# A change to a kernel

A Trainium2 kernel in raw Bass. Each change is traced through the code before it is run; then its result is given, and at the end why.

## The inputs

From the reference program:

~~~python
kernel_name = 'mk_adaln_ffn_d4_seqx_r8_621cd3'
~~~

The reference program's inputs, by name, type and shape:

~~~text
x: float32 [4, 256, 256]
fside_BxSxS_0: float32 [4, 256, 256]
cond_512: float32 [4, 64]
L0_cond_w: float32 [256]
L0_cond_u: float32 [256]
L0_ffn_gate_weight: float32 [128, 256]
L0_ffn_gate_up_proj: float32 [48, 192, 256]
L0_ffn_down_proj: float32 [48, 256, 96]
L0_ffn_old_to_new: int32 [128]
L1_cond_w: float32 [256]
L1_cond_u: float32 [256]
L1_ffn_router_w: float32 [8, 256]
L1_ffn_wg: float32 [8, 256, 176]
L1_ffn_wu: float32 [8, 256, 176]
L1_ffn_wd: float32 [8, 176, 256]
L1_ffn_sg: float32 [256, 352]
L1_ffn_su: float32 [256, 352]
L1_ffn_sd: float32 [352, 256]
L2_cond_w: float32 [256]
L2_cond_u: float32 [256]
L2_ffn_gate_w: float32 [14, 256]
L2_ffn_cls_w: float32 [14, 256]
L2_ffn_extra_scale: float32 [14]
L2_ffn_extra_bias: float32 [14]
L2_ffn_wg: float32 [14, 176, 256]
L2_ffn_wu: float32 [14, 176, 256]
L2_ffn_wd: float32 [14, 256, 176]
L2_ffn_sg: float32 [352, 256]
L2_ffn_su: float32 [352, 256]
L2_ffn_sd: float32 [256, 352]
L3_cond_w: float32 [256]
L3_cond_u: float32 [256]
L3_ffn_gate_weight: float32 [16, 256]
L3_ffn_fc_up_blocks_scale: float32 [16, 16, 128]
L3_ffn_fc_up_global_scale: float32 [1]
L3_ffn_fc_down_blocks_scale: float32 [16, 8, 256]
L3_ffn_fc_down_global_scale: float32 [1]
L3_ffn_fc_up_qweights: int32 [16, 256, 128]
L3_ffn_fc_down_qweights: int32 [16, 128, 256]
~~~

## The kernel

This version passes the check below. Parts that the changes do not touch are left out, as marked.

~~~python
from contextlib import ExitStack
import concourse.bass as bass
from concourse import mybir
P = 128
NB, NT, C = 4, 256, 256
TOK = NB * NT
KT = C // P
HALF = TOK // 2
TT = TOK // P
TH = TT // 2
NL = 4
TD = 64
# ... lines 13 to 27 left out
NE = [0, E1, E2, E3]
NP = [0, 1, 1, 2]
GS = [0] + [P // k for k in NP[1:]]
BK = [0] + [-(-(2 * TOK // GS[l] + NE[l] - 1) // NP[l]) for l in range(1, NL)]
B0 = [sum(BK[:l]) for l in range(NL)]
# ... lines 33 to 46 left out
BM, GM = max(BK), max(k * n for k, n in zip(NP, BK))
# ... lines 48 to 52 left out
assert Q0[2] + QN[2] == NL * UNITS and 4 * QN[1] <= BK[1] and 4 * QN[2] <= BK[2]
assert sum(DQ) == E3 and 2 * DQ[1] <= BK[1] and 2 * DQ[2] <= BK[2]
# ... lines 55 to 66 left out
def wait(eng, sem, value):
    if not isinstance(value, int) or value > 0:
        eng.wait_ge(sem, value)
# ... lines 70 to 73 left out
def build(nc, xT, fT, cond, wu, o2n_row, o2n_col, gwT, rconst, gscale, wglu, wq, s_up, s_down, sel3,
          ident, tri, iota, out):
    with ExitStack() as ctx:
# ... lines 77 to 215 left out
        r_ps = ctx.enter_context(nc.psum_tensor("r_ps", [P, 512], F32))
# ... lines 217 to 235 left out
        xs_turned, xs_ready, bu_done, ba_ready, bh_ready, bd_done, o_ready = (
            sem("xs_turned"), sem("xs_ready"), sem("bu_done"), sem("ba_ready"), sem("bh_ready"),
            sem("bd_done"), sem("o_ready"))
        bt_done, bht_ready, idxg_ready = sem("bt_done"), sem("bht_ready"), sem("idxg_ready")
# ... lines 240 to 288 left out
        def _(sp):
            def load_group(g):
                s = g % 2
                wait(sp, u0_done, 2 * (g - 1))
# ... lines 293 to 296 left out
                wait(sp, d0_done, BG * (g - 1))
# ... lines 298 to 333 left out
            def load_shared(layer):
                first = NE[layer] * I1
                wait(sp, shd_done, NSH * (layer - 1))
# ... lines 337 to 353 left out
            def load_up2():
                sp.wait_ge(bd_done, B0[2])
# ... lines 356 to 360 left out
            def load_parts():
# ... lines 362 to 364 left out
                for t in range(NP[3] * BK[3]):
                    w = t % WB
                    if t >= WB:
                        sp.wait_ge(bd_done, B0[3] + (t - WB) // NP[3] + 1)
# ... lines 369 to 371 left out
            def load_q(e):
                s = e % 2
                wait(sp, w3o_ready, e - 1)
# ... lines 375 to 392 left out
            for layer in range(1, NL):
# ... lines 394 to 409 left out
                for w in range(OB):
                    sp.wait_ge(y_out[w], 16 * len(range(w, B0[layer] + BK[layer], OB)))
# ... lines 412 to 423 left out
        def _(pe):
# ... lines 425 to 447 left out
            def wkv_sums(o):
# ... lines 449 to 453 left out
                wait(pe, ratio_ready, o - 1)
# ... lines 455 to 473 left out
            def turn_c(layer, hf):
                wait(pe, ctok_ready, 4 * layer + 2 * hf)
# ... lines 476 to 509 left out
            def turn_x(g, b):
                j = g * BG + b
                pe.wait_ge(xg_in[j % XG], 16 * (j // XG + 1))
                wait(pe, xT_ready, j)
# ... lines 514 to 517 left out
            def up0(g, pair):
# ... lines 519 to 523 left out
                wait(pe, hT_ready, 2 * g + pair)
# ... lines 525 to 533 left out
            def down0(g):
# ... lines 535 to 537 left out
                for b in range(BG):
                    if b == 0:
                        wait(pe, o_lo_ready, BG * g - 1)
                    if b == 2:
                        wait(pe, o_lo_ready, BG * g)
                    for e in range(EG):
                        mm = pe.matmul(g_ps[e * AG:(e + 1) * AG, b // 2, b % 2 * C:(b % 2 + 1) * C],
                                       hT[:, s, e, b * AG:(b + 1) * AG], wdn[:, s, e, :],
                                       start=True, stop=True, skip_group_check=True)
                    mm.then_inc(d0_done, 1)
            def combine(g, b, hf):
                if hf == 0:
                    pe.wait_ge(o_lo_ready, g * BG + b + 1)
                    pe.wait_ge(P1_ready, g * BG + b + 1)
                first, last = g == b == 0, g == NGR - 1 and b == BG - 1
                for m in range(KT):
                    for n, o in enumerate((o_hi, o_lo)):
                        mm = pe.matmul(y_ps[:, m, hf, :], o[:, b, m * P:(m + 1) * P],
                                       P1[:, b, hf * HALF:(hf + 1) * HALF], start=first and n == 0,
                                       stop=last and n == 1, skip_group_check=True)
                return mm
            def combined(g, b):
                for hf in range(2):
                    mm = combine(g, b, hf)
                mm.then_inc(comb_done, 1)
            POS = 224
            LIST = POS + (TT + 1) * E3
            assert LIST + 2 * BM <= 512
            def positions2(layer):
                n = NE[layer]
                pe.wait_ge(chosen2, layer)
                pe.matmul(r_ps[:, POS:POS + TT * n], tri16[:, :], sel2[:, 0:TT * n],
                          start=True, stop=False, skip_group_check=True)
                for d in range(1, TT + 1):
                    mm = pe.matmul(r_ps[:, POS + d * n:POS + (TT + 1) * n], ones16[:, :],
                                   sel2[:, 0:(TT + 1 - d) * n], start=False, stop=d == TT,
                                   skip_group_check=True)
                mm.then_inc(pos2_done, 1)
            def lists2(layer):
                n = BK[layer]
                pe.wait_ge(AB2_ready, layer)
                for ij in range(2 * TT):
                    mm = pe.matmul(r_ps[:, LIST:LIST + 2 * n].rearrange("p (v k) -> p v k", v=2), A2[:, ij // 2, :, ij % 2],
                                   B2[:, :, ij // 2, 0:n, ij % 2], start=ij == 0, stop=ij == 2 * TT - 1,
                                   skip_group_check=True)
                mm.then_inc(lists2_done, 1)
            def shared_gate(layer, k):
                j, hf = k // 2, k % 2
                n, m, tok = NSH * (layer - 1) + k, SHW[k // 2], slice(hf * HALF, (hf + 1) * HALF)
                if k == 0:
                    pe.wait_ge(wsh_in, 16 * SHQ[layer])
                    wait(pe, sha_ready, n)
                elif k == 2:
                    pe.wait_ge(sha_ready, n - 1)
                elif k == SHEAD:
                    pe.wait_ge(bh_ready, B0[layer] + BK[layer])
                elif k > SHEAD:
                    pe.wait_ge(sha_ready, n)
                for kt in range(KT):
                    mm = pe.matmul(bank_gate(k)[0:m, :], wsu[:, kt, j * P:j * P + m], cnd[:, kt, tok],
                                   start=kt == 0, stop=kt == KT - 1, skip_group_check=True)
                mm.then_inc(shg_done, 1)
            def shared_up(layer, k):
                j, hf = k // 2, k % 2
                n, m, tok = NSH * (layer - 1) + k, SHW[k // 2], slice(hf * HALF, (hf + 1) * HALF)
                if k == 1:
                    pe.wait_ge(ctok_ready, 4 * layer + 4)
                elif k > SHEAD:
                    pe.wait_ge(shh_ready, n)
                for kt in range(KT):
                    mm = pe.matmul(bank_up(k)[0:m, :], wsu[:, KT + kt, j * P:j * P + m], cnd[:, kt, tok],
                                   start=kt == 0, stop=kt == KT - 1, skip_group_check=True)
                mm.then_inc(shu_done, 1)
            def shared_down(layer, k):
                j, hf = k // 2, k % 2
                m = SHW[j]
                pe.wait_ge(shh_ready, NSH * (layer - 1) + k + 1)
                for c in range(KT):
                    mm = pe.matmul(y_ps[:, c, hf, :], wsd[0:m, j, c * P:(c + 1) * P], h_sh[0:m, k % 3, :],
                                   start=j == 0, stop=False, skip_group_check=True)
                mm.then_inc(shd_done, 1)
            def bank2(n):
                return u_ps if n % 2 == 0 else g_ps[:, 0, :]
# ... lines 621 to 628 stand in the diff
                mm.then_inc(xs_turned, 1)
            def block_up(layer, b, e):
# ... lines 631 to 637 stand in the diff
                        pe.wait_ge(down_in[layer], 16 * (2 * KT if layer == 1 else 2))
                    if b < 2:
                        pe.wait_ge(shh_ready, NSH * (layer - 1) + SHEAD)
                    cols = wU[layer][:, :, bass.ds(e * I1, I1)].rearrange("p (q k) n -> p k q n", k=KT)
                    for kt in range(KT):
                        mm = pe.matmul(bank2(n)[:, 0:2 * I1].rearrange("p (q n) -> p q n", q=2), xT_s[:, s, kt, :],
                                       cols[:, kt, :, :], start=kt == 0, stop=kt == KT - 1, skip_group_check=True)
                else:
                    t = NP[3] * b
                    for g in range(NP[3]):
                        pe.wait_ge(w_in[(t + g) % WB], 16 * ((t + g) // WB + 1))
                    for kt in range(KT):
                        for g in range(NP[3]):
                            part = slice(g * GS[3], (g + 1) * GS[3])
                            mm = pe.matmul(bank2(n)[part, 0:P], xT_s[:, s, kt, part],
                                           w3r[:, (t + g) % WB, kt * P:(kt + 1) * P],
                                           start=kt == 0, stop=kt == KT - 1, skip_group_check=True)
                mm.then_inc(bu_done, 1)
# ... lines 656 to 663 stand in the diff
                                          h_s[:, n % 2, h * IH:(h + 1) * IH], ident_s[:, :])
                else:
                    mm = pe.transpose(r_ps[:, KT * P:(KT + 1) * P], h_s[:, n % 2, 0:P], ident_s[:, :])
                mm.then_inc(bt_done, 1)
# ... lines 668 to 674 stand in the diff
                    own = wD[layer][:, bass.ds(e * 2 * C, 2 * C)]
                    for h in range(2):
                        mm = pe.matmul(dst, hT_s[0:IH, s, h, :], own[:, h * C:(h + 1) * C], start=h == 0, stop=h == 1,
                                       skip_group_check=True)
                else:
                    for g in range(NP[3]):
                        part = slice(g * GS[3], (g + 1) * GS[3])
                        mm = pe.matmul(dst[part, :], hT_s[:, s, 0, part], w3r[:, (NP[3] * b + g) % WB, C:2 * C],
                                       start=True, stop=True, skip_group_check=True)
                mm.then_inc(bd_done, 1)
            def expert(layer, b):
                if layer == 3 or b >= BK[layer]:
                    return None
                if b == 0:
                    pe.wait_ge(be_ready, layer)
                return pe.value_load(be[b:b + 1, 0:1], min_val=0, max_val=NE[layer] - 1)
            def final(layer, hf):
                for i in range(TT)[of_half(hf)]:
                    o = i % TH * P
                    pe.wait_ge(yw_ready, TT * (layer - 1) + i + 1)
                    for m in range(KT):
                        mm = pe.matmul(y_ps[:, m, hf, o:o + P], ysb[:, i, m * P:(m + 1) * P], ident_s[:, :],
                                       start=layer == 3 and i % TH == 0, stop=i % TH == TH - 1,
                                       skip_group_check=True)
                mm.then_inc(fin_done, 1)
            pe.wait_ge(in_rc, 6 * 16)
            pe.wait_ge(minus_ready, 1)
            wkv_sums(0)
            wkv_sums(1)
            renumber_gate()
            wkv_sums(2)
            wkv_sums(3)
            logits0(0)
            turn_c(0, 0)
            wkv_sums(4)
            wkv_sums(5)
            positions(0)
            wkv_sums(6)
            wkv_sums(7)
            logits0(1)
            turn_c(0, 1)
            positions(1)
            lists(0)
            lists(1)
            swap_rows()
            for b in range(BG):
                turn_x(0, b)
            for g in range(NGR):
                for b in range(BG):
                    if g + 1 < NGR:
                        turn_x(g + 1, b)
                    if b < 2:
                        up0(g, b)
                    else:
                        down0(g)
                    if g:
                        combined(g - 1, b)
            for hf in range(2):
                for b in range(BG):
                    mm = combine(NGR - 1, b, hf)
                mm.then_inc(y0_done, 1)
            for layer in range(1, NL):
                shared = layer < 3
                for hf in range(2):
                    logits(layer, hf)
                for hf in range(2):
                    turn_c(layer, hf)
                if shared:
                    shared_gate(layer, 0)
                positions2(layer)
                if shared:
                    shared_up(layer, 0)
                    shared_gate(layer, 1)
                    shared_up(layer, 1)
                    shared_gate(layer, 2)
                lists2(layer)
                if shared:
                    shared_up(layer, 2)
                    for k in range(SHEAD):
                        shared_down(layer, k)
                block_turn(layer, 0)
                before, this, after = None, None, expert(layer, 0)
                block_turn(layer, 1)
                block_up(layer, 0, after)
                for b in range(BK[layer]):
                    before, this, after = this, after, expert(layer, b + 1)
                    if b + 2 < BK[layer]:
                        block_turn(layer, b + 2)
                    if b + 1 < BK[layer]:
                        block_up(layer, b + 1, after)
                    turn_h(layer, b)
                    if b:
                        block_down(layer, b - 1, before)
                block_down(layer, BK[layer] - 1, this)
                if shared:
                    for k in range(SHEAD, NSH):
                        shared_gate(layer, k)
                        shared_up(layer, k)
                        if k > SHEAD:
                            shared_down(layer, k - 1)
                final(layer, 0)
                if shared:
                    shared_down(layer, NSH - 1)
                final(layer, 1)
        @block.scalar
        def _(act):
            def sigmoid_x(layer, hf):
                for m in range(KT):
                    if layer:
                        act.wait_ge(x_ready, 4 * (layer - 1) + 2 * hf + m + 1)
                    elif hf == m == 0:
                        act.wait_ge(in_x, 16)
                    act.activation(blk(cnd, hf, m), blk(x, hf, m), ACT.Sigmoid).then_inc(sig_ready, 1)
            def route_exp(hf):
                act.wait_ge(shifted, hf + 1)
                act.activation(ex0[:, of_half(hf), :], lg0[:, of_half(hf), :], ACT.Exp).then_inc(exp0_ready, 1)
            def route_rows(hf):
                act.wait_ge(chosen0, hf + 1)
                act.activation(V[:, hf, 0, :, :], sel16[:, of_half(hf), :], ACT.Copy, scale=row1[:, 0:1])
                for i in range(TH):
                    ins = act.activation(V[:, hf, 1, i, :], sel16[:, hf * TH + i, :], ACT.Copy,
                                         scale=float(P * (hf * TH + i)))
                ins.then_inc(V_ready, 1)
            def store_c(layer, hf):
                for n in range(TH // 2):
                    act.wait_ge(ctok_turned, 4 * layer + 2 * hf + n + 1)
                    i = hf * TH + 2 * n
                    dst = (ctok2 if layer else ctok)[:, i:i + 2, :]
                    act.activation(dst, g_ps[:, n, :].rearrange("p (i c) -> p i c", c=C), ACT.Copy
                                   ).then_inc(ctok_ready, 1)
            def scores_sigmoid(layer):
                act.wait_ge(logits_ready, layer)
                scores = r_ps[:, 0:TT * 2 * E2].rearrange("p (i e) -> p i e", i=TT)
                act.activation(lg[:, :, E2:2 * E2], scores[:, :, E2:2 * E2], ACT.Sigmoid).then_inc(rexp, 1)
            def table_of(function):
                act.activation(scrap[:, :], tf[:, 0:1], function)
            def router_exp(layer):
                n = 2 * E3 if layer == 3 else NE[layer]
                act.wait_ge(lgt, layer)
                act.activation(ex[:, :, 0:n], lg[:, :, 0:n], ACT.Exp).then_inc(rexp, 1)
            def shared_silu(layer, k):
                n, m = NSH * (layer - 1) + k, SHW[k // 2]
                act.wait_ge(shg_done, n + 1)
                wait(act, shh_ready, n - 2)
                act.activation(act_sh[0:m, k % 3, :], bank_gate(k)[0:m, :], ACT.Silu).then_inc(sha_ready, 1)
            def bank2(n):
                return u_ps if n % 2 == 0 else g_ps[:, 0, :]
# ... lines 822 to 834 stand in the diff
                    act.activation(a_s[:, n % 2, 0:I3], bank2(n)[:, 0:I3], ACT.Relu, scale=gsc[:, 0:1]
                                   ).then_inc(ba_ready, 1)
# ... lines 837 to 843 stand in the diff
            def block_out(layer, b):
                n = B0[layer] + b
                act.wait_ge(bd_done, n + 1)
                wait(act, y_out[n % OB], 16 * (n // OB))
                act.activation(o_s[:, n % OB, :], g_ps[:, 1, n % 2 * C:(n % 2 + 1) * C], ACT.Copy,
                               scale=gsc[:, 1:2] if layer == 3 else 1.0).then_inc(o_ready, 1)
            def weigh_first(layer, i):
                if i % TH == 0:
                    act.wait_ge(y_in[i // TH], 16 * layer)
                if i == 0:
                    act.wait_ge(gk_ready, layer)
                act.activation(ysb[:, i, 0:C], ysb[:, i, 0:C], ACT.Copy, scale=gk[:, 0, i:i + 1]
                               ).then_inc(y0w_ready, 1)
            def exp_uk(layer):
                for kt in range(KT):
                    q = RL[layer] + kt * NB
                    e = R[:, q:q + NB, :]
                    if 2 * layer + kt < 5:
                        act.wait_ge(uk_more, 2 * layer + kt - 1)
                        ins = act.activation(e, e, ACT.Exp)
                    else:
                        ins = act.activation(e, fs[:, kt * NB:(kt + 1) * NB, :], ACT.Exp, bias=wus[:, layer, 1, kt:kt + 1])
                ins.then_inc(euk_ready, 1)
            def scale0(o):
                act.wait_ge(ratio_ready, o + 1)
                q = UNIT0[o]
                act.activation(unit(R, q), unit(R, q), ACT.Copy, scale=oscale[:, q:q + 1]).then_inc(R0_ready, 1)
            def move_x(g, b):
                j = g * BG + b
                act.wait_ge(xg_turned, j + 1)
                if b == 0:
                    wait(act, u0_done, 2 * (g - 1))
                act.activation(xT_g[:, g % 2, :, :, b * AG:(b + 1) * AG],
                               r_ps[:, 0:KT * P].rearrange("p (k a e) -> p k e a", k=KT, e=EG), ACT.Copy
                               ).then_inc(xT_ready, 1)
            def silu0(g, pair):
                act.wait_ge(u0_done, 2 * g + pair + 1)
                wait(act, hT_ready, 2 * g + pair - 1)
                bank = u_ps[0:I0, 0:4 * CAP].rearrange("p (e q n) -> p e q n", e=2, q=2)
                act.activation(a0[:, pair, :, :], bank[:, :, 0, :], ACT.Silu).then_inc(a0_ready, 1)
            def out_hi(g, b):
                j = g * BG + b
                act.wait_ge(d0_done, j + 2 if b == 0 else j + 1)
                wait(act, comb_done, j - BG + 1)
                act.activation(o_hi[:, b, :], g_ps[:, b // 2, b % 2 * C:(b % 2 + 1) * C], ACT.Copy,
                               scale=gate0[:, j:j + 1]).then_inc(o_hi_ready, 1)
            act.wait_ge(in_wu, 16)
            act.activation(wexp[:, :, :], wus[:, :, 0, :], ACT.Exp).then_inc(act_done, 1)
            act.wait_ge(act_done, 1)
            act.activation(wexp[:, :, :], wexp[:, :, :], ACT.Exp, scale=-1.0).then_inc(wexp_ready, 1)
            act.wait_ge(tf_ready, 1)
            act.activation(tf[:, :], tfs[:, :], ACT.Exp, scale=-1.0).then_inc(tf_ready, 1)
            for hf in range(2):
                act.wait_ge(kmin_ready, hf + 1)
                act.activation(batches(ek, hf), batches(ek, hf), ACT.Exp).then_inc(ek_ready, 1)
                act.wait_ge(uk_ready, hf + 1)
                act.activation(batches(R, hf), batches(R, hf), ACT.Exp).then_inc(euk_ready, 1)
            for hf in range(2):
                sigmoid_x(0, hf)
            act.wait_ge(in_rc, 6 * 16)
            act.activation(swap[:, :].rearrange("p (e a) -> p e a", e=EG),
                           ident_s[:, :].rearrange("p (a e) -> p e a", e=EG), ACT.Copy).then_inc(swap_ready, 1)
            scale0(0)
            act.wait_ge(gwt_done, 1)
            act.activation(gwn[:, :], r_ps[:, 0:C], ACT.Copy).then_inc(gwn_ready, 1)
            act.wait_ge(gwp_done, 1)
            act.activation(gwp[:, :, :].rearrange("p k e -> p (k e)"), u_ps[:, 0:KT * KEPT], ACT.Copy
                           ).then_inc(gwp_ready, 1)
            for o in range(1, UNITS // 2):
                scale0(o)
            for hf in range(2):
                store_c(0, hf)
                route_exp(hf)
                route_rows(hf)
                if hf == 0:
                    for o in range(UNITS // 2, UNITS):
                        scale0(o)
            for layer in range(1, NL):
                exp_uk(layer)
            for b in range(BG):
# ... lines 924 to 933 left out
            for layer in range(1, NL):
# ... lines 935 to 953 left out
                for b in range(BK[layer]):
                    if b + 2 < BK[layer]:
                        block_move(layer, b + 2)
                    if b + 1 < BK[layer]:
# ... lines 958 to 961 left out
                block_out(layer, BK[layer] - 1)
# ... lines 963 to 970 left out
        def _(dve):
# ... lines 972 to 1025 left out
            def scans0(o):
                wait(dve, ratio_ready, o - 1)
# ... lines 1028 to 1140 left out
            def slots(layer):
                n, k = NE[layer], BK[layer]
# ... lines 1143 to 1159 left out
            def slot_tables(layer):
                k = BK[layer]
# ... lines 1162 to 1175 left out
            def read_lists2(layer):
                k = BK[layer]
# ... lines 1178 to 1187 left out
            def shared_product(layer, k):
# ... lines 1189 to 1191 left out
                wait(dve, shd_done, n - 2)
                dve.tensor_tensor(h_sh[0:m, k % 3, :], act_sh[0:m, k % 3, :], bank_up(k)[0:m, :], ALU.mult
                                  ).then_inc(shh_ready, 1)
            def block_hidden(layer, b):
                n = B0[layer] + b
                wait(dve, bt_done, n - 1)
                bank = u_ps if n % 2 == 0 else g_ps[:, 0, :]
                dve.wait_ge(ba_ready, n + 1)
                if layer < 3:
                    dve.tensor_tensor(h_s[:, n % 2, :], a_s[:, n % 2, :], bank[:, I1:2 * I1], ALU.mult
                                      ).then_inc(bh_ready, 1)
                else:
                    a = a_s[:, n % 2, 0:P]
                    dve.tensor_tensor(h_s[:, n % 2, 0:P], a, a, ALU.mult).then_inc(bh_ready, 1)
# ... lines 1206 to 1211 left out
            def unpack(e):
                s = e % 2
                dve.wait_ge(q_in[s], 16 * (2 + KT) * (e // 2 + 1))
                wait(dve, w3_in[s], 16 * (e // 2))
# ... lines 1216 to 1282 left out
            def route_places(hf):
                wait(dve, lists_done, hf)
# ... lines 1285 to 1319 left out
            def place_tokens(g, b):
                j = g * BG + b
                wait(dve, comb_done, j - BG + 1)
                dve.tensor_scalar(P1[:, b, :], iota_tok[:, :], tokf[:, j:j + 1], None, ALU.is_equal
                                  ).then_inc(P1_ready, 1)
            def hidden0(g, pair):
                dve.wait_ge(a0_ready, 2 * g + pair + 1)
                wait(dve, d0_done, BG * (g - 1))
# ... lines 1328 to 1416 left out
            for layer in range(1, NL):
# ... lines 1418 to 1430 left out
                for b in range(BK[layer]):
# ... lines 1432 to 1455 left out
        def _(pool):
# ... lines 1457 to 1470 left out
            def euk_v(o):
                if o == UNITS // 2:
                    pool.wait_ge(euk_ready, 2)
                wait(pool, num_ready, o - 1)
# ... lines 1475 to 1485 left out
            def gather(g, b):
                j = g * BG + b
                wait(pool, xg_turned, j - XG + 1)
# ... lines 1489 to 1516 left out
            def gather2(layer, b):
                n = B0[layer] + b
                wait(pool, xs_turned, n - XB + 1)
# ... lines 1520 to 1522 left out
            def scatter2(layer, b):
                n = B0[layer] + b
# ... lines 1525 to 1527 left out
            for layer in range(1, NL):
# ... lines 1529 to 1532 left out
                for b in range(BK[layer]):
                    if b and b + XB - 1 < BK[layer]:
# ... lines 1535 to 1539 left out
                scatter2(layer, BK[layer] - 1)
# ... lines 1541 to 1613 left out
~~~

## The check

Each version is built for the chip and then run in the instruction-level simulator with its race detector on. The run must end, and the outputs must be finite and agree with the reference within bounds. A version can fail by a data race, a semaphore race, a deadlock, NaN or inf, wrong values, a read of memory that it has not written, or a refusal by the build. The simulator fills memory that was never written with NaN and refuses most reads of bytes that still belong to an earlier tile. The race detector takes semaphore waits and drains, with what follows from them, as order. Queue order serves between TensorE's matmuls and transposes, except in the row-tile case below; on another engine it does not order a compute instruction's write after an earlier compute instruction's read, whatever the distance. It also counts as data races, when nothing orders them, two engines on one PSUM bank and 32-partition quadrant, reads included; two matmuls from different row tiles of one tiling mode into one bank and quadrant; and two Pool instructions in which different Q7 cores both read or both write the same 16 partitions, the cores being counted from each operand's start partition. A wait on an engine's compute instruction covers its earlier compute instructions. Most reads of SBUF or PSUM bytes last written under another tensor's name are refused, padding included.

## Change 1, to the kernel above

~~~diff
--- before.py
+++ after.py
@@ -621,8 +621,10 @@
             def block_turn(layer, b):
                 n = B0[layer] + b
                 pe.wait_ge(xs_in[n % XB], 16 * (n // XB + 1))
-                wait(pe, xs_ready, n)
-                wait(pe, bht_ready, min(n - 2, B0[layer] + BK[layer]) if b >= 2 else B0[layer])
+                if b < 2:
+                    wait(pe, xs_ready, n)
+                else:
+                    wait(pe, bht_ready, n - 2)
                 for kt in range(KT):
                     mm = pe.transpose(r_ps[:, kt * P:(kt + 1) * P], xs[:, n % XB, kt * P:(kt + 1) * P],
                                       ident_s[:, :])
@@ -631,7 +633,6 @@
                 n = B0[layer] + b
                 s = n % 2
                 pe.wait_ge(xs_ready, n + 1)
-                wait(pe, bh_ready, n - 1)
                 if layer < 3:
                     if b == 0:
                         pe.wait_ge(up_in, 16 * (2 * KT if layer == 1 else 4 * KT + 1))
@@ -656,8 +657,10 @@
             def turn_h(layer, b):
                 n = B0[layer] + b
                 pe.wait_ge(bh_ready, n + 1)
-                pe.wait_ge(xs_ready, min(n + 3, B0[layer] + BK[layer]))
-                wait(pe, bht_ready, n)
+                if b + 2 < BK[layer]:
+                    pe.wait_ge(xs_ready, n + 3)
+                else:
+                    wait(pe, bht_ready, n)
                 if layer < 3:
                     for h in range(2):
                         mm = pe.transpose(r_ps[0:IH, (KT + h) * P:(KT + h + 1) * P],
@@ -668,7 +671,8 @@
             def block_down(layer, b, e):
                 n = B0[layer] + b
                 s = n % 2
-                pe.wait_ge(bht_ready, n + 1)
+                if b == BK[layer] - 1:
+                    pe.wait_ge(bht_ready, n + 1)
                 wait(pe, o_ready, n)
                 dst = g_ps[:, 1, s * C:(s + 1) * C]
                 if layer < 3:
@@ -822,13 +826,11 @@
             def block_move(layer, b):
                 n = B0[layer] + b
                 act.wait_ge(xs_turned, n + 1)
-                wait(act, bu_done, n - 1)
                 act.activation(xT_s[:, n % 2, :, :].rearrange("p k n -> p (k n)"), r_ps[:, 0:KT * P], ACT.Copy
                                ).then_inc(xs_ready, 1)
             def block_act(layer, b):
                 n = B0[layer] + b
                 act.wait_ge(bu_done, n + 1)
-                wait(act, bh_ready, n - 1)
                 if layer < 3:
                     act.activation(a_s[:, n % 2, 0:I1], bank2(n)[:, 0:I1], ACT.Silu).then_inc(ba_ready, 1)
                 else:
@@ -837,7 +839,6 @@
             def move_h(layer, b):
                 n = B0[layer] + b
                 act.wait_ge(bt_done, n + 1)
-                wait(act, bd_done, n - 1)
                 m, k = (IH, 2) if layer < 3 else (P, 1)
                 act.activation(hT_s[0:m, n % 2, 0:k, :].rearrange("p h n -> p (h n)"),
                                r_ps[0:m, KT * P:(KT + k) * P], ACT.Copy).then_inc(bht_ready, 1)
~~~

### Trace

1. Hunks in order.
 - `block_turn`: for b < 2 it keeps only `xs_ready >= n`; for b >= 2 it keeps only `bht_ready >= n-2`. It touches `r_ps[:, 0:256]`.
 - `block_up`: drops `bh_ready >= n-1`. It touches `u_ps` / `g_ps[:, 0]`.
 - `turn_h`: waits `xs_ready >= n+3` when b+2 < BK, else `bht_ready >= n`. It touches `r_ps` columns from 256.
 - `block_down`: `bht_ready >= n+1` stays only for the last block. It touches `hT_s` and `g_ps[:, 1]`.
 - `block_move` drops `bu_done >= n-1` (`xT_s`), `block_act` drops `bh_ready >= n-1` (`a_s`), and `move_h` drops `bd_done >= n-1` (`hT_s`).

2. Queue orders. PE per layer: turn(0), turn(1), up(0), then per b: turn(b+2), up(b+1), turn_h(b), down(b-1), and finally down(BK-1). On ACT the visible loop starts with `block_move(layer, b + 2)`; lines 958 to 961 are left out. The block waits there fit block_act(b+1), move_h(b), block_out(b-1), with moves 0 and 1 and act 0 ahead of the loop. BK is large: 2*1024/128 = 16, plus NE-1, so b = 2 exists; B0[1] = BK[0] = 0.

3. `block_up`: what orders up(n) after the DVE read of the same bank by hidden(n-2)? up(b+1) is issued after turn_h(b-1), which has `pe.wait_ge(bh_ready, n + 1)` with n of block b-1. For n=5 that is turn_h(3) waiting `bh_ready >= 4`, exactly the removed n-1. For up(0) of a layer, the previous layer's last turn_h waited `bh_ready >= B0`. The removed wait was redundant.

4. `turn_h`, middle trip b=5 in layer 1: `xs_ready >= 8` means move(7). On ACT, move(7) is in iteration 5, after move_h(4), so the bank reads by move_h(4) are covered. Tail b = BK-2: `bht_ready >= n` is move_h(BK-3), and move(BK-1) belongs to that same ACT iteration, ahead of it. First trip b=0: `xs_ready >= B0+3` covers moves 0, 1 and 2. Both arms hold under the assumed order.

5. `block_down`: down(b-1) reads `hT_s` written by move_h(b-1). It follows turn_h(b), whose `xs_ready >= n+3` is move(b+2), after move_h(b-1) on ACT. In the tail, turn_h(b) waits `bht_ready >= n`, which is move_h(b-1) itself. The last block keeps its own wait. This is covered.

6. `block_move(n)` overwrites `xT_s[n%2]`, last read by up(n-2). `xs_turned >= n+1` is turn(n), issued after up(n-2): turn(2) follows up(0). MATMULs complete in program order (the Trainium skill, TensorE page), so the wait carries up(n-2) too. Across layers, turn(B0) is after all earlier ups.
 `block_act(n)`: `bu_done >= n+1` is up(n), which is behind turn_h(n-2) and its wait on `bh_ready >= n-1`. Closed.
 `move_h(n)`: `bt_done >= n+1` is turn_h(n), issued after down(n-2). Closed.

7. `block_turn`, b >= 2, steady case. turn(n) overwrites `r_ps[:, 0:256]`, last read by move(n-1). Is `bht_ready >= n-2` enough? For b=5 in layer 1 it asks for value 3, move_h(2). ACT iteration 2 is move(4), act(3), move_h(2), so move(4) = n-1 precedes it. That covers the steady case.

8. `block_turn`, the first such trip, b=2. n = B0+2, so the wait is `bht_ready >= B0[layer]`. In layer 1 that is value 0, and `wait` emits nothing for values not above 0. In layers 2 and 3 it asks only for the previous layer's last move_h. The needed event is move(layer, 1), `xs_ready >= B0+2`, which the removed line `wait(pe, xs_ready, n)` gave.
 Does any other PE wait before turn(2) give it? turn(1) waited `xs_ready >= B0+1`. up(0) has `pe.wait_ge(xs_ready, n + 1)`, again B0+1, which is move(0) only. The value B0+2 is first asked for by up(1), issued after turn(2).

9. Indirect routes to move(1). move(1) waits `xs_turned >= B0+2`, so it can start only after turn(1).
 - up(0) waits `shh_ready` for SHEAD head units; shared_down of those heads already waited for them before turn(0), so these increments predate move(1).
 - `up_in`, `down_in`, `w_in` and `be_ready` are loads and tables. The printed load guards wait on `bd_done` and shared counts, none of which can lie between move(1) and turn(2).
 - `xs_in` for block 2: gather2 waits `xs_turned >= n-XB+1`, a PE count. Its other lines are partly left out. If it were behind scatter2(0), it would need `o_ready`, which needs down(0), issued after turn(2), and the passing version would stall; so no such route is present.
 - expert(layer, 1) is a read of `be` on PE, with no ACT wait.
 Nothing orders them.

10. The collision in numbers, layer 1: after turn(1) completes, `xs_turned` is 2. ACT starts move(1), reading `r_ps[:, 0:256]` on all four quadrants. PE needs only up(0)'s waits and the long prefetched `xs_in` of block 2, then transposes into `r_ps[:, 0:128]`. That is the same bytes and the same bank and quadrants, a PE write against an ACT read. The Trainium skill (PSUM page) says to guard by bank × quadrant, and that colliding readers can get wrong data. It is also a plain write-after-read with no order.

11. `block_turn`, b < 2: the dropped `bht_ready >= B0` matters for move_h of the previous layer's last block. down(BK-1) of that layer kept `bht_ready >= n+1` = B0 of the new layer, so this one is covered. turn(1) has `xs_ready >= B0+1`, move(0). Fine.

12. Weighing: seven removals are covered by neighbouring waits, but turn(2) in every layer loses its only order after move(1). The detector works from waits, so the fault does not depend on luck in timing. No cyclic wait was found, since waits were mainly removed, and no semaphore clear changes. Wrong values could follow, but the unordered pair should be reported first. The forecast is a data race on `r_ps` between PE `block_turn(1, 2)` and ACT `block_move(1, 1)`.

Verdict before the run: it fails with a data race (chance of passing: 4 in 100).

### Result

The version failed with a data race.

~~~text
PsumBankConflict: PSUM bank conflict (core 0): PE WRITE(r_ps) and the earlier Activation READ(r_ps) both use PSUM bank 7, partitions 0-31, and nothing orders them: the earlier instruction is Activation instruction #155 and engine PE is only synchronized with Activation instructions through #154.
Prior Instruction I-5982 : ACT Activation wait:S[xs_turned]>=2 out=[dt.float32@xT_s_set+256:[[512, 128], [1, 256]]] in=[dt.float32@r_ps_set:[[512, 128], [1, 256]], 0, 1, 0] func=ActivationFunctionType.Copy  update:S[xs_ready]++1
Current Instruction I-2380 :  PE Matmult wait:S[xs_in2]>=16 out=[dt.float32@r_ps_set:[[512, 128], [1, 128]]] in=[dt.float32@ident_s_set:[[128, 128], [1, 128]], dt.float32@xs_set+512:[[1536, 128], [1, 128]]] start_tensor_calc=True stop_tensor_calc=True is_transpose=True tile_size=(128, 128) tile_position=(0, 0) 
~~~

## Trying a fix

Steps 8 to 10 found it: `S[xs_turned]>=2` into `xT_s_set+256` marks the ACT read as `block_move(1, 1)`; `S[xs_in2]>=16` marks the PE write as `block_turn(1, 2)`. The repair must supply `xs_ready >= B0[layer] + 2` before `block_turn(layer, 2)`.

~~~diff
--- before.py
+++ after.py
@@ -622,5 +622,5 @@
                 n = B0[layer] + b
                 pe.wait_ge(xs_in[n % XB], 16 * (n // XB + 1))
-                if b < 2:
+                if b < 3:
                     wait(pe, xs_ready, n)
                 else:
~~~

Turn 2 of each layer now waits for moves 0 and 1. Its lost `bht_ready >= B0[layer]` is already given by the previous layer's last `block_down`. From b = 3, `move_h(b - 3)` likely follows `block_move(b - 1)` in the partly left-out ACT loop. `block_move(layer, 1)` needs only earlier PE work, so no cycle appears. The remaining risk is another dropped wait whose cover rests on left-out lines; the recount finds none, so passing is likely. Chance of passing: 92 in 100.

The patched version passed the check.

The pass confirms the added order between move 1 and turn 2, with the rest of the change kept; no hunk was tested alone, and the patched version was not run on a chip. The patch cures the fault. It gives up only the `bht_ready` form of the wait at b = 2; the overlap it removes was the fault. The forecast's order of the left-out ACT loop is an inference, so "the recount finds none" was too strong: the covers of `turn_h`, of `block_down` and of `block_turn` from b = 3 rest on those lines.

## Why change 1 failed

The rule is that two engines, here PE and ACT, may not touch one PSUM bank and quadrant unordered; it stands in the message and in the Trainium skill's PSUM page. A later-stage counter can stand in for `xs_ready` only where its value is reached after the needed move. At b = 2 the value `B0[layer]` counts no `move_h` of the layer, and the first one comes too late to wait for, since `turn_h(layer, 0)` stands behind turn 2 on PE. Before the change, the unconditional `wait(pe, xs_ready, n)` protected turn 2.

By that page colliding reads mostly get wrong data, and the bytes also overlap, so a run on a chip can give wrong values, depending on timing (not run).

The trace in hindsight. Step 8 decided it, and step 10 named the reported pair.

Step 2, "BK is large: 2*1024/128 = 16, plus NE-1", is false for layer 3: `GS[3]` = 64 and `NP[3]` = 2 give ceil((31 + E3)/2). b = 2 exists all the same.

Step 9's list of the printed load guards is short: `load_group` also waits on `u0_done` and `d0_done`, and `load_q` on `w3o_ready`. The report shows that none of them orders the pair in layer 1.

The "seven removals" of step 12 fit the waits dropped or narrowed outside `block_turn`; the `bht_ready` wait dropped there for b < 2 is an eighth, covered by step 11.

Steps 4, 5 and 7 rest on the inferred ACT order of the left-out lines, and step 9 partly on left-out gather lines. The pass of the patched version settles the doubts of steps 4, 5 and 7 for the checker, since every other removal remains there. The message of the failing run settles step 9 for layer 1: nothing orders the pair. The same gap in layers 2 and 3 was not run to a report.

To carry over. When a wait on one counter is replaced by a wait on a later-stage counter with a lag, evaluate the first trips of every layer: the value may be zero or the previous layer's total, and then the wait misses the accesses of the prologue.
